# A change to a kernel

A Trainium2 kernel in raw Bass. Each change is traced through the code before it is run; then its result is given, and at the end why.

## The inputs

From the reference program:

~~~python
kernel_name = 'mk_macaron_d1_jaxref_r8_8198d4'
~~~

The reference program's inputs, by name, type and shape:

~~~text
L0_attn_x: float32 [2, 1024, 256]
L0_attn_Wq: float32 [256, 256]
L0_attn_bq: float32 [256]
L0_attn_Wk: float32 [256, 64]
L0_attn_bk: float32 [64]
L0_attn_Wv: float32 [256, 64]
L0_attn_bv: float32 [64]
L0_attn_Wo: float32 [256, 256]
L0_attn_bo: float32 [256]
L0_ffn_w_gate: float32 [256, 1024]
L0_ffn_w_up: float32 [256, 1024]
L0_ffn_w_down: float32 [1024, 256]
~~~

## The kernel

This version passes the check below. Parts that the changes do not touch are left out, as marked.

~~~python
import concourse.bass as bass
from concourse import mybir
from collections import namedtuple
from contextlib import ExitStack
F32 = mybir.dt.float32
F32R = mybir.dt.float32r
BF16 = mybir.dt.bfloat16
ALU = mybir.AluOpType
ACT = mybir.ActivationFunctionType
P = 128
EPS = 1e-5
ROPE_BASE = 10000.0
# ... lines 13 to 22 left out
Programs = namedtuple("Programs", "tensor scalar vector gpsimd sync")
# ... lines 24 to 45 left out
class Region:
    def __init__(self, nc, at):
        self.nc, self.at = nc, at
# ... lines 49 to 57 left out
class Homes:
    def __init__(self, usual, homes):
        self.usual, self.homes = usual, homes
# ... lines 61 to 64 left out
def banks(nc, groups):
    with ExitStack() as listed:
        return [[listed.enter_context(nc.psum_tensor(name, shape, F32)) for name, shape in group] for group in groups]
class NormedChunks:
    def __init__(self, nc, ctx, tag, x, ident, N, keep_all=False, region=None, xt_ps=None):
        self.keep_all = keep_all
        _, self.TILES, self.C = x.shape
        self.x, self.ident, self.N = x, ident, N
        self.TPC = N // P
        self.KT = self.C // P
        TPC, C, KT = self.TPC, self.C, self.KT
        def sb(name, shape, dt):
            if region is not None:
                return region.take(f"{tag}_{name}", shape, dt)
            return ctx.enter_context(nc.sbuf_tensor(f"{tag}_{name}", shape, dt))
        def sem(name):
            return ctx.enter_context(nc.semaphore(f"{tag}_{name}"))
        self.stats = sb("stats", [P, TPC, 6], F32)
        kept = self.TILES if keep_all else TPC
        self.mean_var = sb("mean_var", [P, kept, 2], F32)
        self.var_eps = sb("var_eps", [P, kept], F32)
        self.rstd = sb("rstd", [P, kept], F32)
        self.minus_half = sb("minus_half", [P, TPC], F32)
        self.xn = sb("xn", [P, TPC, C], F32)
        self.xt_hi = sb("xt_hi", [P, KT, N], F32R)
        self.xt_lo = sb("xt_lo", [P, KT, N], F32R)
        self.xt_ps = xt_ps if xt_ps is not None else ctx.enter_context(nc.psum_tensor(f"{tag}_xt_ps", [P, KT, N], F32))
        self.passed = sem("passed")
        self.stats_step = sem("stats_step")
        self.stats_ready = sem("stats_ready")
        self.var_ready = sem("var_ready")
        self.rstd_ready = sem("rstd_ready")
        self.xn_ready = sem("xn_ready")
        self.xt_done = sem("xt_done")
        self.hi_ready = sem("xt_hi_ready")
        self.lo_ready = sem("xt_lo_ready")
        self.xt_used = sem("xt_used")
# ... lines 102 to 105 left out
    def statistics(self, dve, c):
# ... lines 107 to 110 left out
        for t in range(self.TPC):
            wait_apart(dve, self.stats_step, c * self.TPC + t + 1, self.passed)
            last = dve.bn_aggr(self.mean_var[:, self.kept(c, t), :].rearrange("p a c -> p (a c)"),
                               self.stats[:, t, :])
        last.then_inc(self.stats_ready, 1)
    def exponents(self, pool):
        pool.memset(self.minus_half[:], -0.5).then_inc(self.var_ready, 1)
    def inverse_deviation(self, pool, c):
        wait_apart(pool, self.stats_ready, c + 1, self.passed)
        tiles = self.kept(c, 0, self.TPC)
        pool.tensor_scalar(self.var_eps[:, tiles], self.mean_var[:, tiles, 1], EPS, None, ALU.add).then_inc(self.var_ready, 1)
# ... lines 122 to 129 left out
    def transpose(self, pe, c):
        for t in range(self.TPC):
            pe.wait_ge(self.xn_ready, c * self.TPC + t + 1)
            for k in range(self.KT):
                last = pe.transpose(self.xt_ps[:, k, t * P:(t + 1) * P], self.xn[:, t, k * P:(k + 1) * P],
                                    self.ident[:])
        last.then_inc(self.xt_done, 1)
# ... lines 137 to 149 left out
    def products(self, pe, c, k, weights, banks, first_use):
        for n, (w_part, xt, ready) in enumerate(((0, self.xt_hi, self.hi_ready), (1, self.xt_hi, None),
                                                 (0, self.xt_lo, self.lo_ready))):
            if first_use and ready is not None:
                pe.wait_ge(ready, c * self.KT + k + 1)
            for w, bank in zip(weights, banks):
                last = pe.matmul(bank, w[w_part], xt[:, k, :], start=(k == 0 and n == 0), stop=(k == self.KT - 1 and n == 2))
        return last
XLoads = namedtuple("XLoads", "pieces ident_ready ident_bf raw")
class WeightLoads:
    def __init__(self, nc, ctx, tag, loads):
        self.loads = loads
        self.loaded = [ctx.enter_context(nc.semaphore(f"{tag}_loaded{n}")) for n in range(len(loads))]
        self.hi_ready = ctx.enter_context(nc.semaphore(f"{tag}_w_hi_ready"))
        self.ready = ctx.enter_context(nc.semaphore(f"{tag}_w_ready"))
# ... lines 165 to 168 left out
    def low_parts(self, dve, n):
        _, _, read, hi, lo = self.loads[n]
        dve.wait_ge(self.hi_ready, n + 1)
        dve.tensor_tensor(lo, read, hi.bitcast(F32), ALU.subtract).then_inc(self.ready, 1)
# ... lines 173 to 179 stand in the diff
    wg, wu, wd = weights
    BLKS = wd[0].shape[1]
    J = 4
    N = 512
    TPC = N // P
    CHUNKS = TILES // TPC
    SPARSIFY_STEPS = 10
    assert BLKS == 2 and CHUNKS >= 3
    def sb(name, shape, dt):
        if joined:
            return joined.region.take(f"{tag}_{name}", shape, dt)
        return ctx.enter_context(nc.sbuf_tensor(f"{tag}_{name}", shape, dt))
    def pb(name, shape, dt=F32):
        return ctx.enter_context(nc.psum_tensor(f"{tag}_{name}", shape, dt))
    def sem(name):
        return ctx.enter_context(nc.semaphore(f"{tag}_{name}"))
    normed = joined.normed if joined else NormedChunks(nc, ctx, tag, x, ident, N)
# ... lines 197 to 204 left out
    tilt = sb("tilt", [P, N], BF16)
    rank = sb("rank", [P, J, N], BF16)
    hs = sb("hs", [P, J, N], F32)
    hs_hi = sb("hs_hi", [P, BLKS, J, N], F32R)
# ... lines 209 to 215 stand in the diff
    dve_step = sem("dve_step")
    hs_ready = sem("hs_ready")
    hi_ready = sem("hi_ready")
    lo_ready = sem("lo_ready")
    hs_free = sem("hs_free")
    y_done = sem("y_done")
    y_added = sem("y_added")
    stored = sem("stored")
# ... lines 224 to 228 left out
    def tensor(pe):
        def gate_up(c, blk, j, first):
            i = j % 2
            if first and j == 1 and joined:
# ... lines 233 to 247 stand in the diff
            pe.wait_ge(lo_ready, n)
            for t in range(TPC):
                rows = slice(t * P, (t + 1) * P)
                for m, (hp, wp) in enumerate(((hs_hi, wd[0]), (hs_hi, wd[1]), (hs_lo, wd[0]))):
                    last = pe.matmul(y_ps[:, t, :], hp[:, blk, j, rows], wp[:, blk, j, :],
                                     start=(blk == 0 and j == 0 and m == 0 and t % 2 == 0),
                                     stop=(blk == BLKS - 1 and j == J - 1 and m == 2),
                                     skip_group_check=True)
            if j == J - 1:
                last.then_inc(hs_free, 1)
                if blk == BLKS - 1:
                    pe.drain().then_inc(y_done, 1)
        def stage(c, blk, hidden=True, multiply=True, first=False, more=True):
            for j in range(J):
                if hidden:
                    gate_up(c, blk, j, first)
                    if blk == 1 and j == 1 and more:
                        normed.transpose(pe, c + 1)
                    if joined and c == 0:
                        joined.project(pe, blk, j)
                if multiply:
                    down(c - 1, blk, j)
        pe.sem_inc(hs_free, BLKS)
# ... lines 271 to 276 left out
        stage(0, 0, multiply=False, first=True)
        if first_loads:
            pe.wait_ge(w_loads.ready, 4)
        stage(0, 1, multiply=False)
# ... lines 281 to 288 left out
        stage(CHUNKS, 0, hidden=False)
        stage(CHUNKS, 1, hidden=False)
    def scalar(act):
        def high_part(c, blk, j):
            if j == 0:
                act.wait_ge(hs_free, c * BLKS + blk + 1)
            act.wait_ge(hs_ready, (c * BLKS + blk) * J + j + 1)
            act.activation(hs_hi[:, blk, j, :], hs[:, j, :], ACT.Copy).then_inc(hi_ready, 1)
        def stage(c, blk, hidden=True, sparse=True, more=True):
            for j in range(J):
                n = (c * BLKS + blk) * J + j + 1
                turn = hidden and more and blk == 1 and j == J - 1
# ... lines 301 to 308 stand in the diff
                if hidden:
                    act.activation(silu[:, j % 2, :], gu[j % 2][0][:], ACT.Silu).then_inc(silu_ready, 1)
                if sparse and j == J - 1:
                    high_part(*before(c, blk), 0)
                if hidden:
                    act.wait_ge(h_ready, n)
                    act.activation(a[:, blk, j, :], h[:, blk, j, :], ACT.Abs).then_inc(abs_ready, 1)
            if sparse:
                for j in range(1, J):
                    high_part(*before(c, blk), j)
# ... lines 319 to 327 left out
        stage(0, 0, sparse=False)
# ... lines 329 to 334 left out
        stage(CHUNKS, 0, hidden=False)
    def vector(dve):
        def sparsify(c, blk, part):
# ... lines 338 to 343 left out
            if part == 0:
                dve.wait_ge(abs_ready, (b + 1) * J)
# ... lines 346 to 352 left out
            if part == 2:
# ... lines 354 to 358 left out
                dve.wait_ge(hi_ready, b * J)
                dve.wait_ge(lo_ready, b * J)
            for j in {2: (0,), 3: (1, 2, 3)}.get(part, ()):
                keep(c, blk, j)
        def keep(c, blk, j):
            op, bound = (ALU.is_le, 0.0) if j % 2 else (ALU.is_ge, 1.0)
            dve.wait_ge(dve_step, (c * BLKS + blk) * SPARSIFY_STEPS + 7 + j)
            dve.scalar_tensor_tensor(out=hs[:, j, :], in0=rank[:, j, :], scalar=bound, in1=h[:, blk, j, :],
                                     op0=op, op1=ALU.mult).then_inc(hs_ready, 1)
        def add_down(c):
            dve.wait_ge(y_done, c + 1)
            rows = x[:, bass.ds(c * TPC, TPC), :].rearrange("p t c -> p (t c)")
            dve.scalar_tensor_tensor(out=rows, in0=y_ps[:].rearrange("p t c -> p (t c)"), scalar=0.5, in1=rows,
# ... lines 372 to 385 stand in the diff
                    if j == 1:
                        if first_loads and isinstance(c, int) and c == 0:
                            dve.wait_ge(x_loaded[1], 16)
                        if joined:
                            joined.tiles_ready(dve, c + 1)
                        normed.statistics(dve, c + 1)
                    if j == J - 1:
                        normed.normalise(dve, c + 1)
                if j in extra:
                    w_loads.low_parts(dve, extra[j])
                if joined and isinstance(c, int) and c == 0:
                    joined.fill(dve, blk, j)
        if first_loads:
            dve.wait_ge(x_loaded[0], 16)
        if not joined:
            normed.statistics(dve, 0)
            if first_loads:
                w_loads.low_parts(dve, 0)
            normed.normalise(dve, 0)
            if first_loads:
                w_loads.low_parts(dve, 1)
# ... lines 407 to 420 stand in the diff
        for part in range(3):
            sparsify(CHUNKS - 1, 1, part)
            if part == 0:
                add_down(CHUNKS - 2)
        for j in range(1, J):
            keep(CHUNKS - 1, 1, j)
            last_low_part(j - 1)
        last_low_part(J - 1)
        add_down(CHUNKS - 1)
    def gpsimd(pool):
        def low_parts(c, blk):
            pool.wait_ge(hs_free, c * BLKS + blk + 1)
            for j in range(J):
                pool.wait_ge(hi_ready, (c * BLKS + blk) * J + j + 1)
# ... lines 435 to 452 left out
    def sync(sp):
# ... lines 454 to 460 left out
        if out_rows is not None:
            for c in range(0, CHUNKS):
                sp.wait_ge(y_added, c + 1)
                sp.dma_start(out_rows[:, bass.ds(c * TPC, TPC), :],
                             x[:, bass.ds(c * TPC, TPC), :]).then_inc(stored, 16)
            sp.wait_ge(stored, CHUNKS * 16)
        else:
            sp.wait_ge(y_added, CHUNKS)
    return Programs(tensor, scalar, vector, gpsimd, sync)
def qkv_phase(nc, x, ident, w_raw, raw_loaded, bias_cols, bv_row, cos_t, sin_t, q_rows, k_rows, v, group_rows):
    N = 512
    B_T = x.shape[1] * P
    CHUNKS = B_T // N
    QM = 2
    UNITS = QM + 1
    _, KVH, _, HD = v.shape
    KV = KVH * HD
    with ExitStack() as ctx:
        def sb(name, shape, dt):
            return ctx.enter_context(nc.sbuf_tensor(f"qkv_{name}", shape, dt))
        def pb(name, shape, dt=F32):
            return ctx.enter_context(nc.psum_tensor(f"qkv_{name}", shape, dt))
        def sem(name):
            return ctx.enter_context(nc.semaphore(f"qkv_{name}"))
        normed = NormedChunks(nc, ctx, "qkv", x, ident, N, keep_all=True)
        TPC, KT = normed.TPC, normed.KT
# ... lines 487 to 510 left out
        PARTS = 3
        stored = group_rows.stored
        block = ctx.enter_context(nc.Block())
        @block.tensor
        def _(pe):
            def units(c, first=False, more=True):
                for u in range(UNITS):
# ... lines 518 to 522 left out
                    for k in range(KT):
                        cols = [slice((2 * u + which) * P, (2 * u + which + 1) * P) for which in range(2)]
                        last = normed.products(pe, c, k, [[part[:, k, col] for part in (w_hi, w_lo)] for col in cols],
# ... lines 526 to 531 left out
            def values(c):
                col = 2 * UNITS * P
                for t in range(TPC):
                    rows = slice(t * P, (t + 1) * P)
                    n = 0
                    for k in range(KT):
                        for ws, xs in ((w_hi, normed.xt_hi), (w_lo, normed.xt_hi), (w_hi, normed.xt_lo)):
                            last = pe.matmul(v_ps[:, t, :], xs[:, k, rows], ws[:, k, col:col + KV],
# ... lines 540 to 629 left out
        def _(pool):
            def add_turned(c, u):
                pool.wait_ge(by_ready, c * UNITS + u + 1)
                pool.tensor_tensor(turned[:, u, :], by_cos[:, u, :], by_sin[:, u, :], ALU.add).then_inc(turned_ready, 1)
# ... lines 634 to 652 left out
        def _(sp):
# ... lines 654 to 657 left out
            def store(c):
                tokens = bass.ds(c * N, N)
                for u in range(UNITS):
                    for part, ready in enumerate((hi_ready, mid_ready, lo_ready)):
                        rows = (q_rows[u * P:(u + 1) * P, PARTS * part:PARTS * (part + 1), tokens] if u < QM
                                else k_rows[:, part::PARTS, tokens])
                        src = parts[:rows.shape[0], u, part, :]
                        sp.wait_ge(ready, c * UNITS + u + 1)
                        sp.dma_start(rows, src[:, None, :].to_broadcast([rows.shape[0], PARTS, N]))\
                          .then_inc(stored[u][part], 16)
# ... lines 668 to 675 left out
            group_rows.wait_stored(sp, CHUNKS)
            sp.wait_ge(v_ready, CHUNKS)
class GroupRows:
    LOADS = 2
    def __init__(self, nc, ctx, q_rows, k_rows, T, HD):
        HEADS, KVH = q_rows.shape[0] // HD, k_rows.shape[0] // HD
        self.T, self.KVH, self.QPK, self.ROWS = T, KVH, HEADS // KVH, q_rows.shape[1] * HD
        self.q_groups = q_rows.rearrange("(g i d) r t -> g (d r) i t", i=self.QPK, d=HD)
        self.k_groups = k_rows.rearrange("(g d) r t -> g (d r) t", d=HD)
        self.at = {}
        def sb(name, shape):
            tiles = []
            for e in range(2):
                self.at[f"{name}{e}"] = next_free(nc)
                tiles.append(ctx.enter_context(nc.sbuf_tensor(f"{name}{e}", shape, BF16)))
            return tiles
        self.mq, self.sq = sb("mq", [P, self.QPK, T]), sb("sq", [P, self.QPK, T])
        self.mk, self.sk = sb("mk", [P, T]), sb("sk", [P, T])
        self.filled = ctx.enter_context(nc.semaphore("rows_filled"))
        self.m_loaded = [ctx.enter_context(nc.semaphore(f"m_loaded{e}")) for e in range(2)]
        self.stored = [[ctx.enter_context(nc.semaphore(f"rows_stored{u}_{part}")) for part in range(3)] for u in range(3)]
    def wait_stored(self, sp, chunks):
        for sems in self.stored:
            for sem in sems:
                sp.wait_ge(sem, 16 * chunks)
# ... lines 701 to 710 left out
    def load_m(self, sp, g):
        e, b, head = g % 2, g // self.KVH, g % self.KVH
        tokens = slice(b * self.T, (b + 1) * self.T)
        sp.dma_start(self.mq[e][:self.ROWS], self.q_groups[bass.ds(head, 1), :, :, tokens]
                     .rearrange("g r i t -> r (g i) t")).then_inc(self.m_loaded[e], 16)
# ... lines 716 to 722 stand in the diff
        self.QC = T // N
        self.HEADS = C // HD
        self.PER_K = P // HD
        KT = self.KT
        assert QPK * 32 == P and KT == 2 and TILES * P == 2 * T
        tokens = TILES * P
        def sem(name):
            return ctx.enter_context(nc.semaphore(f"out_{name}"))
        at = late.at
        self.num = late.take("out_num", [P, KT, tokens], F32)
        self.at_lo = late.take("out_at_lo", [P, KT, tokens], F32R, over=at)
        at = late.at
        self.den = late.take("out_den", [P, KT, tokens], F32)
        self.at_hi = late.take("out_at_hi", [P, KT, tokens], F32R, over=at)
# ... lines 737 to 748 stand in the diff
        self.lo_ready = sem("lo_ready")
        self.last_inverted = sem("last_inverted")
        self.last_quotient = sem("last_quotient")
        self.last_hi_ready = sem("last_hi_ready")
        self.last_lo_ready = sem("last_lo_ready")
        self.y_done = sem("y_done")
        self.y_added = sem("y_added")
        self.EARLY = [(0, k, qc) for qc in range(self.QC) for k in range(KT)] + [(1, 0, qc) for qc in range(self.QC)]
        self.PIECES = 4
        self.PIECE = N // self.PIECES
    def direct(self, g):
        return g // self.KVH == 1 and g % self.KVH >= self.KVH // 2
    def stores(self, g):
        return sum(2 * self.QPK if self.direct(n) else self.QPK + 1 for n in range(g % 2, g + 1, 2))
    def wait_stored(self, engine, g, qc):
        engine.wait_ge(self.stored[g % 2][qc], 16 * self.stores(g))
    def columns(self, b, qc):
# ... lines 766 to 783 stand in the diff
                for qc in range(self.QC):
                    self.wait_stored(dve, g, qc)
        first = self.QC * self.HEADS
# ... lines 787 to 804 stand in the diff
        pool.wait_ge(self.quotient_ready, n + 1)
        pool.tensor_copy(hi, num).then_inc(self.hi_ready, 1)
        pool.wait_ge(self.hi_ready, n + 1)
        pool.tensor_tensor(self.at_lo[:, k, cols], num, hi.bitcast(F32), ALU.subtract).then_inc(self.lo_ready, 1)
    def split_weights(self, pool):
        pool.wait_ge(self.wo_loaded, 16)
        pool.tensor_copy(self.wo[0][:], self.wo_raw[:]).then_inc(self.wo_hi_ready, 1)
        pool.wait_ge(self.wo_hi_ready, 1)
        pool.tensor_tensor(self.wo[1][:], self.wo_raw[:], self.wo[0][:].bitcast(F32), ALU.subtract).then_inc(self.wo_lo_ready, 1)
    def last_invert(self, dve, qc, piece):
# ... lines 815 to 818 left out
        part = self.den[:, 1, at:at + self.PIECE]
        dve.reciprocal(part, part).then_inc(self.last_inverted, 1)
    def last_split(self, dve, qc):
        cols = self.columns(1, qc)
        num, hi = self.num[:, 1, cols], self.at_hi[:, 1, cols]
        dve.wait_ge(self.last_inverted, self.PIECES * (qc + 1))
        dve.tensor_tensor(num, num, self.den[:, 1, cols], ALU.mult).then_inc(self.last_quotient, 1)
        dve.wait_ge(self.last_quotient, qc + 1)
        dve.tensor_copy(hi, num).then_inc(self.last_hi_ready, 1)
        dve.wait_ge(self.last_hi_ready, qc + 1)
        dve.tensor_tensor(self.at_lo[:, 1, cols], num, hi.bitcast(F32), ALU.subtract).then_inc(self.last_lo_ready, 1)
    def project(self, pe, pair):
        b, qc = divmod(pair // 2, self.QC)
# ... lines 832 to 836 left out
        if pair >= 2:
            pe.wait_ge(self.y_added, pair - 1)
        for half in range(2):
            rows = slice((2 * pair + half) * P, (2 * pair + half + 1) * P)
            n = 0
            for k in range(self.KT):
                for at, wo in ((self.at_hi, self.wo[0]), (self.at_hi, self.wo[1]), (self.at_lo, self.wo[0])):
                    last = pe.matmul(self.y_ps[pair % 2][:, half, :], at[:, k, rows], wo[:, k, :],
                                     start=(half == 0 and n == 0), stop=(n == 3 * self.KT - 1), skip_group_check=True)
                    n += 1
        last.then_inc(self.y_done, 1)
    def add(self, dve, pair, x_biased):
        dve.wait_ge(x_biased, 2 * pair + 2)
        dve.wait_ge(self.y_done, pair + 1)
        rows = self.x[:, 2 * pair:2 * pair + 2, :].rearrange("p t c -> p (t c)")
        dve.tensor_tensor(rows, self.y_ps[pair % 2][:].rearrange("p t c -> p (t c)"), rows, ALU.add).then_inc(self.y_added, 1)
def attention_programs(nc, ctx, group_rows, v, region, s_ps, m_ps, o_ps, output, normed, ident_bf, x, bo_row, T, HD):
# ... lines 854 to 856 left out
    KVH = v.shape[1]
    B = x.shape[1] * P // T
    GROUPS = B * KVH
    QPK = group_rows.QPK
    KB = T // P
    N = 512
    QC = T // N
    TPC = N // P
# ... lines 865 to 867 left out
    for qc in range(QC):
        full = [(kb, 0, N, 0) for kb in range(TPC * qc)]
        ends = [(TPC * qc + i, i * P, N - i * P, i * P) for i in range(TPC)]
        joined = (ends[3][0], ends[3][1], P, 0)
# ... lines 872 to 880 left out
    MU = len(M_UNITS)
# ... lines 882 to 887 left out
    S_BANKS = 3
# ... lines 889 to 933 left out
    def sem(name):
        return ctx.enter_context(nc.semaphore(f"att_{name}"))
# ... lines 936 to 943 left out
    sums = [sb(f"sums{qc}", [P, N], F32) for qc in range(QC)]
# ... lines 945 to 949 left out
    shift_loaded = [sem(f"shift_loaded{i}") for i in range(QC)]
# ... lines 951 to 960 left out
    masked = sem("masked")
    pv_done = sem("pv_done")
    o_taken = sem("o_taken")
# ... lines 964 to 973 stand in the diff
            kind, count = bank_user(g, i)
            if kind == "max":
                count = min(count, GROUPS * MU)
            if count <= 0:
                return
            pe.wait_ge(m_taken if kind == "max" else shift_t_ready, count)
        def m_item(g, i):
            kind, number = ITEMS[i]
            bank = i % M_BANKS
            if kind == "turn":
                if g == 0 and number:
                    return
                pe.wait_ge(shift_ready, QC * g + 1 - number)
                wait_bank(g, i)
                for t in range(TPC):
                    last = pe.transpose(t_ps[bank][:, t * P:(t + 1) * P],
                                        shift[number][:, t, :, :].rearrange("p h s -> p (h s)"), ident_bf[:])
                last.then_inc(t_done, 1)
# ... lines 992 to 998 left out
        def s_head(g, u, h):
# ... lines 1000 to 1008 left out
            for kb, q0, w, at in pieces:
                last = pe.matmul(s_ps[(u * QPK + h) % S_BANKS][:, at:at + w], sk[g % 2][:, kb * P:(kb + 1) * P],
                                 sq[g % 2][:, h, qc * N + q0:qc * N + q0 + w], start=True, stop=True)
            last.then_inc(s_done, 1)
        def value_unit(g, u):
# ... lines 1014 to 1017 left out
            if u in CHUNK_FIRST:
                pe.wait_ge(o_taken, QC * g + qc)
# ... lines 1020 to 1022 left out
            for kb, q0, w, at in pieces:
                for h in range(QPK):
                    last = pe.matmul(o_ps[32 * h:32 * (h + 1), q0:q0 + w], vs[g % 2][:, kb, :],
                                     probs[u % len(probs)][:, h, at:at + w],
                                     start=(u in CHUNK_FIRST), stop=(u in CHUNK_LAST), skip_group_check=True)
            last.then_inc(pv_done, 1)
        def group(g):
            groups_left = GROUPS - 1 - g
            for u in range(SU):
# ... lines 1032 to 1041 left out
                if g == LAST and u in PAIR_AFTER:
                    if PAIR_AFTER[u] == 0:
                        pe.wait_ge(m_taken, GROUPS * MU)
                        pe.wait_ge(shift_t_ready, GROUPS * QC)
# ... lines 1046 to 1057 left out
    def vector(dve):
        def m_unit(g, m):
# ... lines 1060 to 1063 left out
            if kc == t // TPC:
                dve.tensor_tensor_reduce(out=scratch[bank][:, :n], in0=m_ps[bank][:, :n], in1=causal[:, N - n:], scale=1.0,
                                         scalar=LOWEST, op0=ALU.add, op1=ALU.max, accum_out=top_of).then_inc(m_taken, 1)
            else:
                dve.tensor_reduce(top_of, m_ps[bank][:, :n], mybir.AxisListType.X, ALU.max).then_inc(m_taken, 1)
        def join_maxima(g, qc):
            dve.wait_ge(m_taken, g * MU + (MU if qc else MU_HALF))
            dve.wait_ge(shift_ready, QC * g + qc)
# ... lines 1072 to 1098 left out
    def scalar(act):
# ... lines 1100 to 1106 left out
        def take_shift(g, qc):
            act.wait_ge(t_done, QC * g + qc + 1)
# ... lines 1109 to 1111 left out
        def take_sums(g, qc):
            act.wait_ge(pv_done, g * SU + CHUNK_LAST[qc] + 1 + len(probs))
            if g:
                output.wait_stored(act, g - 1, qc)
            act.activation(sums[qc][:], o_ps[:], ACT.Copy).then_inc(o_taken, 1)
# ... lines 1117 to 1119 left out
        def group(g):
            for u in range(SU):
                for h in range(QPK):
                    if u + AHEAD < SU:
                        exponentials(g, u + AHEAD, h)
                    elif g < LAST:
                        exponentials(g + 1, u + AHEAD - SU, h)
                    if h == 0 and u:
                        chunk_end(g, u - 1)
                    elif h == 0 and g:
                        chunk_end(g - 1, SU - 1)
                if u in TURN_AT and g < LAST:
# ... lines 1132 to 1137 stand in the diff
                exponentials(0, u, h)
        take_shift(0, 1)
        for g in range(GROUPS):
            group(g)
    def gpsimd(pool):
# ... lines 1143 to 1148 left out
        def stage_values(g):
            b, head = g // KVH, g % KVH
            pool.tensor_copy(vs[g % 2][:, :, 0:HD], v[:, head, b * KB:(b + 1) * KB, :]).then_inc(v_staged, 1)
        def add_bias(g):
            tile = x[:, g:g + 1, :].rearrange("p a c -> p (a c)")
            pool.tensor_tensor(tile, tile, bo[:], ALU.add).then_inc(x_biased, 1)
        def split_maxima(g, qc):
            pool.wait_ge(top_ready, 2 * (QC * g + qc + 1))
            pool.tensor_tensor(shift[qc][:, :, :, 1], top[:], shift[qc][:, :, :, 0], ALU.subtract)\
                .then_inc(shift_ready, 1)
        def group(g):
# ... lines 1160 to 1162 left out
            for u in DIAGONAL:
                if u == SU - 1 and g < LAST:
                    split_maxima(g + 1, 1)
                mask(g, u)
                if u == CHUNK_LAST[0] and g < LAST:
# ... lines 1168 to 1173 stand in the diff
                        normed.inverse_deviation(pool, 0)
        pool.memset(causal[:], 0.0).then_inc(masks_ready, 1)
        pool.wait_ge(masks_ready, 1)
        pool.affine_select(out=causal[:, N - P:], in_=causal[:, N - P:], compare_op=ALU.is_ge, fill=MASKED, base=0,
# ... lines 1178 to 1182 left out
        for e in range(2):
            pool.memset(vs[e][:, :, HD:2 * HD], 1.0).then_inc(ones_ready, 1)
        pool.wait_ge(ones_ready, 4)
        stage_values(0)
# ... lines 1187 to 1193 stand in the diff
    def sync(sp):
        LOADS = group_rows.LOADS
        load_m = group_rows.load_m
        def copy_s(g):
# ... lines 1198 to 1201 left out
        def load_shift(g, qc):
            sp.wait_ge(shift_t_ready, QC * g + qc + 1)
            for h in range(QPK):
                sp.dma_start(sq[g % 2][ROWS:ROWS + SHIFT, h, qc * N:(qc + 1) * N],
# ... lines 1206 to 1212 stand in the diff
            load_m(sp, g + 2)
        def group(g):
            if g < LAST:
                sp.wait_ge(s_done, QPK * SU * g)
                copy_s(g + 1)
                load_shift(g + 1, 0)
# ... lines 1219 to 1229 stand in the diff
        copy_s(0)
# ... lines 1231 to 1243 stand in the diff
        if (blk, j) == (0, 0):
            output.add(dve, 4, x_biased)
        if (blk, j) == (0, 1):
            output.add(dve, 5, x_biased)
            output.last_invert(dve, 1, 0)
        if (blk, j) == (0, 2):
            for piece in range(1, output.PIECES):
# ... lines 1251 to 1263 stand in the diff
    HID = w_gate.shape[1]
    KT, BLKS, J = C // P, HID // 512, 4
    FIRST = 512 // P
    KV = bv.shape[0]
    KVH = KV // HD
    with ExitStack() as ctx:
        def sb(name, shape, dt, on=ctx):
            return on.enter_context(nc.sbuf_tensor(name, shape, dt))
# ... lines 1272 to 1275 left out
        wg = [sb(f"wg_{n}", [P, KT, BLKS, J, P], F32R) for n in parts]
        wu = [sb(f"wu_{n}", [P, KT, BLKS, J, P], F32R) for n in parts]
        wd = [sb(f"wd_{n}", [P, BLKS, J, C], F32R) for n in parts]
        x_rows = x_in.rearrange("b (t p) c -> p (b t) c", p=P)
# ... lines 1280 to 1285 stand in the diff
        qkv_raw = sb("qkv_raw", [P, KT, w_qkv.shape[1]], F32, until_qkv)
        with ExitStack() as in_ffn1:
            raw_g, raw_u = (sb(f"raw_{n}", [P, BLKS, KT, 512], F32, in_ffn1) for n in ("g", "u"))
            raw_d = sb("raw_d", [P, BLKS, J, C], F32, in_ffn1)
            loads = []
            for b in range(BLKS):
                for w, raw, (hi, lo) in ((w_gate, raw_g, wg), (w_up, raw_u, wu)):
# ... lines 1293 to 1297 left out
            x_loads = XLoads([(x[:, :FIRST], x_rows[:, :FIRST]), (x[:, FIRST:], x_rows[:, FIRST:])],
                             ctx.enter_context(nc.semaphore("ident_ready")), ident_bf,
# ... lines 1300 to 1306 left out
        N = FIRST * P
        s_ps, m_ps, (o_ps,) = banks(nc, [[(f"att_s_ps{i}", [P, N]) for i in range(3)], [(f"att_m_ps{i}", [P, N]) for i in range(4)],
                                         [("att_o_ps", [P, N])]])
        _, out_ps, _ = banks(nc, [[(f"out_unused{i}", [P, N]) for i in range(5)],
                                  [(f"out_y_ps{i}", [P, 2, C]) for i in range(2)], [("out_unused5", [P, N])]])
        (gate0, up0, gate1), (xt_ps,), (y_ps,), (up1,) = banks(nc, [[("ffn2_gate0", [P, N]), ("ffn2_up0", [P, N]), ("ffn2_gate1", [P, N])],
                                                                    [("ffn2_xt_ps", [P, KT, N])], [("ffn2_y_ps", [P, FIRST, C])],
                                                                    [("ffn2_up1", [P, N])]])
        hole = Region(nc, bottom)
        m_hole, s_hole = Region(nc, group_rows.at["mq0"]), Region(nc, group_rows.at["sq0"])
        normed = NormedChunks(nc, ctx, "ffn2", x, ident, N, xt_ps=xt_ps,
                              region=Homes(hole, {"ffn2_xn": m_hole, "ffn2_xt_hi": m_hole, "ffn2_xt_lo": s_hole}))
        late_hole = Region(nc, hole.at)
# ... lines 1320 to 1332 stand in the diff
def rope_tables(T, B, HD):
    import numpy as np
    inverse = (1.0 / np.float32(ROPE_BASE) ** (np.arange(0, HD, 2, dtype=np.float32) / np.float32(HD))).astype(np.float32)
    angles = np.outer(np.arange(T, dtype=np.float32), inverse).astype(np.float32)
    cos = np.repeat(np.cos(angles), 2, axis=1).T
    sin = np.repeat(np.sin(angles), 2, axis=1).T * np.tile(np.array([[-1.0], [1.0]], np.float32), (HD // 2, 1))
    return (np.ascontiguousarray(np.tile(cos, (P // HD, B)), dtype=np.float32),
# ... lines 1340 to 1342 left out
def kernel(**inputs):
# ... lines 1344 to 1348 left out
    B, T, C = x.shape
    HD = 8
# ... lines 1351 to 1366 left out
~~~

## The check

Each version is built for the chip and then run in the instruction-level simulator with its race detector on. The run must end, and the outputs must be finite and agree with the reference within bounds. A version can fail by a data race, a semaphore race, a deadlock, NaN or inf, wrong values, a read of memory that it has not written, or a refusal by the build. The simulator fills memory that was never written with NaN and refuses most reads of bytes that still belong to an earlier tile.

## Change 1, to the kernel above

~~~diff
--- before.py
+++ after.py
@@ -173,7 +173,7 @@
     def load(self, sp, n):
         dram, tile, *_ = self.loads[n]
         sp.dma_start(tile, dram).then_inc(self.loaded[n], 16)
-Joined = namedtuple("Joined", "normed region gu y_ps take_bank project fill tiles_ready")
+Joined = namedtuple("Joined", "normed region gu y_ps take_bank y_free project fill tiles_ready")
 def ffn_programs(nc, ctx, tag, x, weights, ident, first_loads=None, out_rows=None, joined=None):
     _, TILES, C = x.shape
     KT = C // P
@@ -209,7 +209,8 @@
     hs_lo = sb("hs_lo", [P, BLKS, J, N], F32R)
     gu = joined.gu if joined else [[pb(f"{w}{i}", [P, N]) for w in ("gate", "up")] for i in range(2)]
     y_ps = joined.y_ps if joined else pb("y_ps", [P, TPC, C])
-    gu_done = sem("gu_done")
+    gate_done = sem("gate_done")
+    up_done = sem("up_done")
     silu_ready = sem("silu_ready")
     h_ready = sem("h_ready")
     abs_ready = sem("abs_ready")
@@ -233,15 +234,23 @@
                 joined.take_bank(pe)
             if not (first and j < 2):
                 pe.wait_ge(h_ready, (c * BLKS + blk) * J + j - 1)
-            for k in range(KT):
-                last = normed.products(pe, c, k, [[part[:, k, blk, j, :] for part in w] for w in (wg, wu)],
-                                       [ps[:] for ps in gu[i]], first_use=(blk == 0 and j == 0))
-                if k == KT - 1:
-                    last.then_inc(gu_done, 1)
-                elif k == 0 and blk == BLKS - 1 and j == J - 1:
-                    last.then_inc(normed.xt_used, 1)
+            if blk == BLKS - 1 and j == J - 1:
+                for k in range(KT):
+                    last = normed.products(pe, c, k, [[part[:, k, blk, j, :] for part in w] for w in (wg, wu)],
+                                           [ps[:] for ps in gu[i]], first_use=False)
+                    if k == 0:
+                        last.then_inc(normed.xt_used, 1)
+                last.then_inc(up_done, 1)
+            else:
+                for w, ps in zip((wg, wu), gu[i]):
+                    for k in range(KT):
+                        last = normed.products(pe, c, k, [[part[:, k, blk, j, :] for part in w]], [ps[:]],
+                                               first_use=(blk == 0 and j == 0 and w is wg))
+                    last.then_inc(gate_done if w is wg else up_done, 1)
         def down(c, blk, j):
             if blk == 0 and j == 0:
+                if joined and c == 0:
+                    joined.y_free(pe)
                 pe.wait_ge(y_added, c)
             n = (c * BLKS + blk) * J + j + 1
             pe.wait_ge(hi_ready, n)
@@ -301,8 +310,10 @@
                 if turn:
                     act.wait_ge(normed.xt_used, c + 1)
                     normed.high_parts(act, c + 1, 0)
-                if hidden:
-                    act.wait_ge(gu_done, n)
+                if hidden and blk == BLKS - 1 and j == J - 1:
+                    act.wait_ge(up_done, n)
+                elif hidden:
+                    act.wait_ge(gate_done, (c * BLKS + blk) * J - c + j + 1)
                 if turn:
                     for k in range(1, KT):
                         normed.high_parts(act, c + 1, k)
@@ -372,14 +383,15 @@
                                      op0=ALU.mult, op1=ALU.add).then_inc(y_added, 1)
         def stage(c, blk, hidden=True, sparse=True, add=True, more=True, extra={}):
             for j in range(J):
-                if blk == 0 and j == 0 and add:
-                    add_down(c - 2)
                 if hidden:
                     if blk == 1 and j == J - 1 and more:
                         for k in range(KT):
                             normed.low_parts(dve, c + 1, k)
+                    dve.wait_ge(up_done, (c * BLKS + blk) * J + j + 1)
                     dve.wait_ge(silu_ready, (c * BLKS + blk) * J + j + 1)
                     dve.tensor_tensor(h[:, blk, j, :], gu[j % 2][1][:], silu[:, j % 2, :], ALU.mult).then_inc(h_ready, 1)
+                if blk == 1 and j == J - 1 and add:
+                    add_down(c - 1)
                 if sparse:
                     sparsify(*before(c, blk), j)
                 if blk == 0 and more and hidden:
@@ -407,14 +419,14 @@
             for k in range(KT):
                 normed.low_parts(dve, 0, k)
         stage(0, 0, sparse=False, add=False, extra={0: 2, 1: 3, 2: 4, 3: 5} if first_loads else {})
-        stage(0, 1)
-        stage(1, 0, add=False)
+        stage(0, 1, add=False)
+        stage(1, 0)
         stage(1, 1)
         for c in range(2, CHUNKS - 1):
             stage(c, 0)
             stage(c, 1)
         stage(CHUNKS - 1, 0, more=False)
-        stage(CHUNKS - 1, 1, more=False)
+        stage(CHUNKS - 1, 1, add=False, more=False)
         def last_low_part(j):
             dve.wait_ge(hi_ready, (CHUNKS * BLKS - 1) * J + j + 1)
             dve.tensor_tensor(hs_lo[:, 1, j, :], hs[:, j, :], hs_hi[:, 1, j, :].bitcast(F32), ALU.subtract).then_inc(lo_ready, 1)
@@ -716,7 +728,7 @@
         sp.dma_start(self.mk[e][:self.ROWS], self.k_groups[bass.ds(head, 1), :, tokens]
                      .rearrange("g r t -> r (g t)")).then_inc(self.m_loaded[e], 16)
 class Output:
-    def __init__(self, nc, ctx, late, hole, x, wo_rows, KVH, QPK, HD, T, N, y_banks):
+    def __init__(self, nc, ctx, late, hole, x, wo_rows, inverse_rows, KVH, QPK, HD, T, N, y_banks):
         self.x, self.wo_rows, self.KVH, self.QPK, self.HD, self.T, self.N = x, wo_rows, KVH, QPK, HD, T, N
         _, TILES, C = x.shape
         self.KT = C // P
@@ -737,12 +749,14 @@
         self.wo = [late.take(f"wo_{n}", [P, KT, C], F32R) for n in ("hi", "lo")]
         self.wo_raw = hole.take("wo_raw", [P, KT, C], F32)
         self.den_rows = hole.take("out_den_rows", [self.HEADS * self.QC + self.PER_K * self.QC, N], F32)
+        self.inverse_rows = inverse_rows
         self.y_ps = y_banks
         self.wo_loaded = sem("wo_loaded")
         self.wo_hi_ready = sem("wo_hi_ready")
         self.wo_lo_ready = sem("wo_lo_ready")
         self.stored = [[sem(f"stored{e}_{qc}") for qc in range(self.QC)] for e in range(2)]
         self.inverted = sem("inverted")
+        self.inverse_stored = sem("inverse_stored")
         self.spread_done = [sem(f"spread_done{b}") for b in range(2)]
         self.quotient_ready = sem("quotient_ready")
         self.hi_ready = sem("hi_ready")
@@ -766,18 +780,19 @@
         return slice(b * self.T + qc * self.N, b * self.T + (qc + 1) * self.N)
     def den_row(self, b, k, qc):
         return (qc * self.HEADS + k * self.PER_K) if b == 0 else (self.QC * self.HEADS + qc * self.PER_K)
-    def store(self, sp, sums, g, qc):
+    def store(self, queue, sums, g, qc, numerators=True, denominators=True):
         b, head = g // self.KVH, g % self.KVH * self.QPK
         k, first = head // self.PER_K, head % self.PER_K
         cols, HD, stored = self.columns(b, qc), self.HD, self.stored[g % 2][qc]
         for h in range(self.QPK):
             rows = slice((first + h) * HD, (first + h + 1) * HD)
-            sp.dma_start(self.num[rows, k, cols], sums[qc][32 * h:32 * h + HD]).then_inc(stored, 16)
-            if self.direct(g):
-                sp.dma_start(self.den[rows, k, cols], sums[qc][32 * h + HD:32 * h + 2 * HD]).then_inc(stored, 16)
+            if self.direct(g) and denominators:
+                queue.dma_start(self.den[rows, k, cols], sums[qc][32 * h + HD:32 * h + 2 * HD]).then_inc(stored, 16)
+            if numerators:
+                queue.dma_start(self.num[rows, k, cols], sums[qc][32 * h:32 * h + HD]).then_inc(stored, 16)
         if not self.direct(g):
             row = self.den_row(b, k, qc) + first
-            sp.dma_start(self.den_rows[row:row + self.QPK], sums[qc][HD:P:32]).then_inc(stored, 16)
+            queue.dma_start(self.den_rows[row:row + self.QPK], sums[qc][HD:P:32]).then_inc(stored, 16)
     def invert(self, dve, b, piece):
         if piece == 0:
             for g in ((self.KVH - 2, self.KVH - 1) if b == 0 else (self.KVH + self.KVH // 2 - 2, self.KVH + self.KVH // 2 - 1)):
@@ -787,18 +802,24 @@
         rows = self.den_rows[0:first] if b == 0 else self.den_rows[first:first + self.QC * self.PER_K]
         part = rows[:, piece * self.PIECE:(piece + 1) * self.PIECE]
         dve.reciprocal(part, part).then_inc(self.inverted, 1)
+    def store_inverse(self, sp, b):
+        sp.wait_ge(self.inverted, self.PIECES * (b + 1))
+        first = self.QC * self.HEADS
+        rows = slice(0, first) if b == 0 else slice(first, first + self.QC * self.PER_K)
+        count = rows.stop - rows.start
+        sp.dma_start(self.inverse_rows[rows], self.den_rows[rows][:, None, :].to_broadcast([count, self.HD, self.N]))\
+          .then_inc(self.inverse_stored, 16)
     def spread(self, sp, b):
-        sp.wait_ge(self.inverted, self.PIECES * (b + 1))
+        sp.wait_ge(self.inverse_stored, 16 * (b + 1))
         for n, k, qc in self.EARLY:
             if n == b:
                 row = self.den_row(b, k, qc)
-                for d in range(self.HD):
-                    sp.dma_start(self.den[d:P:self.HD, k, self.columns(b, qc)], self.den_rows[row:row + self.PER_K])\
-                      .then_inc(self.spread_done[b], 16)
+                sp.dma_start(self.den[:, k, self.columns(b, qc)],
+                             self.inverse_rows[row:row + self.PER_K].rearrange("h d n -> (h d) n")).then_inc(self.spread_done[b], 16)
     def split(self, pool, n):
         b, k, qc = self.EARLY[n]
         chunks = len([c for c in self.EARLY if c[0] == b])
-        pool.wait_ge(self.spread_done[b], 16 * self.HD * chunks)
+        pool.wait_ge(self.spread_done[b], 16 * chunks)
         cols = self.columns(b, qc)
         num, hi = self.num[:, k, cols], self.at_hi[:, k, cols]
         pool.tensor_tensor(num, num, self.den[:, k, cols], ALU.mult).then_inc(self.quotient_ready, 1)
@@ -964,10 +985,11 @@
     passed = sem("passed")
     x_biased = sem("x_biased")
     LAST = GROUPS - 1
+    WEIGHTS_AT = 2
     PAIR_AFTER = {1: 0, 2: 1, 5: 2, 6: 3}
     TURN_AFTER = 7
-    INVERT = {GROUPS // 2 + 2: 0, GROUPS // 2 + 5: 1}
-    INVERT_AT = (24, 30, 36, 42)
+    INVERT = {GROUPS // 2 + 2: 0, GROUPS // 2 + 6: 1}
+    INVERT_AT = (6, 12, 18, 24)
     SPLIT = {GROUPS // 2 + 3: (0, 1), GROUPS // 2 + 4: (2, 3), GROUPS // 2 + 6: (4, 5)}
     def tensor(pe):
         def wait_bank(g, i):
@@ -1132,6 +1154,8 @@
                     take_shift(g + 1, TURN_AT.index(u))
             if g == LAST:
                 chunk_end(g, SU - 1)
+                act.wait_ge(o_taken, QC * GROUPS)
+                output.store(act, sums, g, QC - 1, numerators=False)
         take_shift(0, 0)
         for u in range(AHEAD):
             for h in range(QPK):
@@ -1168,6 +1192,8 @@
                     split_maxima(g + 1, 0)
                 if u == CHUNK_LAST[0]:
                     add_bias(g)
+                    if g == WEIGHTS_AT + 1:
+                        output.split_weights(pool)
                     for n in SPLIT.get(g, ()):
                         output.split(pool, n)
                     if g == LAST:
@@ -1187,7 +1213,6 @@
         normed.exponents(pool)
         for qc in range(QC):
             split_maxima(0, qc)
-        output.split_weights(pool)
         pool.wait_ge(bo_loaded, 16)
         for g in range(GROUPS):
             group(g)
@@ -1206,7 +1231,7 @@
                              shift_t[qc][h * SHIFT:(h + 1) * SHIFT, :]).then_inc(shift_loaded[qc], 16)
         def store_sums(g, qc):
             sp.wait_ge(o_taken, QC * g + qc + 1)
-            output.store(sp, sums, g, qc)
+            output.store(sp, sums, g, qc, denominators=(g, qc) != (LAST, QC - 1))
         def next_m(g):
             sp.wait_ge(s_loaded[g % 2], 16 * LOADS * (g // 2 + 1))
             sp.wait_ge(m_done, MU * (g + 1))
@@ -1219,11 +1244,15 @@
             store_sums(g, 0)
             if g < LAST:
                 load_shift(g + 1, 1)
+            if g + 1 in INVERT:
+                output.store_inverse(sp, INVERT[g + 1])
             if g + 3 < GROUPS:
                 next_m(g + 1)
-            store_sums(g, 1)
+            if g == WEIGHTS_AT:
+                sp.dma_start(output.wo_raw[:], output.wo_rows).then_inc(output.wo_loaded, 16)
             if g + 1 in INVERT:
                 output.spread(sp, INVERT[g + 1])
+            store_sums(g, 1)
         sp.dma_start(bo[:], bo_row.partition_broadcast(P)).then_inc(bo_loaded, 16)
         load_m(sp, 1)
         sp.wait_ge(group_rows.filled, 8)
@@ -1231,13 +1260,14 @@
         load_shift(0, 0)
         load_shift(0, 1)
         next_m(0)
-        sp.dma_start(output.wo_raw[:], output.wo_rows).then_inc(output.wo_loaded, 16)
         for g in range(GROUPS):
             group(g)
     def take_bank(pe):
         pe.wait_ge(o_taken, GROUPS * QC)
+    def y_free(pe):
+        pe.wait_ge(output.y_added, len(PAIR_AFTER) * B)
     def project(pe, blk, j):
-        pair = {(0, 0): 4, (0, 1): 5, (1, 0): 6, (1, 2): 7}.get((blk, j))
+        pair = {(0, 0): 4, (0, 1): 5, (1, 1): 6, (1, 3): 7}.get((blk, j))
         if pair is not None:
             output.project(pe, pair)
     def fill(dve, blk, j):
@@ -1251,13 +1281,13 @@
                 output.last_invert(dve, 1, piece)
         if (blk, j) == (0, 3):
             output.last_split(dve, 1)
-        if (blk, j) == (1, 0):
+        if (blk, j) == (1, 1):
             output.add(dve, 6, x_biased)
-        if (blk, j) == (1, 2):
+        if (blk, j) == (1, 3):
             output.add(dve, 7, x_biased)
     def tiles_ready(dve, c):
         dve.wait_ge(output.y_added, TPC // 2 * (c + 1))
-    return Programs(tensor, scalar, vector, gpsimd, sync), (take_bank, project, fill, tiles_ready)
+    return Programs(tensor, scalar, vector, gpsimd, sync), (take_bank, y_free, project, fill, tiles_ready)
 def build(nc, x_in, w_qkv, bias_cols, bv, w_o, bo, w_gate, w_up, w_down, cos_t, sin_t, out, HD=8, SPLIT=9):
     B, T, C = x_in.shape
     TILES = B * T // P
@@ -1280,6 +1310,7 @@
         out_rows = out.rearrange("b (t p) c -> p (b t) c", p=P)
         q_rows = nc.dram_tensor("q_rows", [C, SPLIT, B * T], BF16).ap()
         k_rows = nc.dram_tensor("k_rows", [KV, SPLIT, B * T], BF16).ap()
+        inverse_rows = nc.dram_tensor("inverse_rows", [3 * P // 4, HD, FIRST * P], F32).ap()
         bottom = next_free(nc)
         qkv_raw_loaded = ctx.enter_context(nc.semaphore("qkv_raw_loaded"))
         until_qkv = ctx.enter_context(ExitStack())
@@ -1320,13 +1351,13 @@
         att_region = Region(nc, above)
         late_at = nc.sbuf_usable_end // 32 * 32 - 4 * (2 * KT * TILES * P + 2 * KT * C)
         late = Region(nc, late_at)
-        output = Output(nc, ctx, late, hole, x, w_o.rearrange("(k p) n -> p k n", p=P), KVH, C // HD // KVH, HD, T, N, out_ps)
-        attention, (take_bank, project, fill, tiles_ready) = attention_programs(
+        output = Output(nc, ctx, late, hole, x, w_o.rearrange("(k p) n -> p k n", p=P), inverse_rows, KVH, C // HD // KVH, HD, T, N, out_ps)
+        attention, (take_bank, y_free, project, fill, tiles_ready) = attention_programs(
             nc, ctx, group_rows, v, att_region, s_ps, m_ps, o_ps, output, normed, ident_bf, x, bo, T, HD)
         assert att_region.at <= late_at
         hs_hole = Region(nc, group_rows.at["mq1"])
         homes = Homes(s_hole, {**dict.fromkeys(("ffn2_silu", "ffn2_rank", "ffn2_both_low", "ffn2_tilt"), late_hole), "ffn2_hs": hs_hole})
-        joined = Joined(normed, homes, [[gate0, up0], [gate1, up1]], y_ps, take_bank, project, fill, tiles_ready)
+        joined = Joined(normed, homes, [[gate0, up0], [gate1, up1]], y_ps, take_bank, y_free, project, fill, tiles_ready)
         ffn2 = ffn_programs(nc, ctx, "ffn2", x, (wg, wu, wd), ident, out_rows=out_rows, joined=joined)
         assert late_hole.at <= group_rows.at["mq0"] and s_hole.at <= late_at
         run(nc, ctx, attention, ffn2)
~~~

### Trace

1. Hunks in order.
 - `Joined` gains `y_free`.
 - `gu_done` becomes `gate_done` and `up_done`.
 - `gate_up` finishes the gate bank and then the up bank, except at the last unit of a chunk.
 - `down` calls `y_free`.
 - ACT and DVE waits follow the new semaphores.
 - `add_down` moves from (c, 0, 0) to (c, 1, 3), and the `add=` flags change.
 - `Output` gains `inverse_rows` and `inverse_stored`. `store` gets a queue and two flags. `store_inverse` is new, and `spread` reads DRAM.
 - `INVERT`, `INVERT_AT` and `WEIGHTS_AT` change.
 - ACT stores the last denominators.
 - `split_weights` and the `wo_raw` load move into groups.
 - The SP order in `group` changes.
 - `project` and `fill` move to (1, 1) and (1, 3).
 - A DRAM tensor of [96, 8, 512] F32 is added.

2. Semaphore counts. BLKS=2 and J=4, so `gate_done` gets 7 increments per chunk and `up_done` gets 8. The ACT wait is `(c * BLKS + blk) * J - c + j + 1`. At (0,0,0) it is 1, at (0,1,2) it is 7, at (1,0,0) it is 8-1+0+1=8, and at (1,1,2) it is 14. Chunk 1 delivers increments 8 to 14, so these agree. At (c,1,3) ACT waits `up_done` n=8c+8, which is right.

3. Does Silu read a bank that PE is writing? Gate and up are separate [P, 512] F32 tensors of 2 KiB, one bank each. The Trainium skill's PSUM page makes collisions a matter of bank and quadrant, so reading gate while PE writes up is clean. Overwriting gate or `silu[:, j % 2]` needs h of j-2. PE takes `h_ready` before either product, and `gate_done` follows that wait. DVE waits for both `up_done` and `silu_ready`.

4. xt buffers. `first_use` is set only for wg at (0,0), whose products run over both k, hi and lo, before wu starts, so wu reads ready data. At (c,1,3) k=0 covers both banks before `xt_used`, and the k=1 high part waits for `up_done`. `start` still occurs at k=0, n=0 for each bank.

5. `add_down`. With TILES=16, CHUNKS=4. Calls are stage(1,1): 0, stage(2,1): 1, the tail: 2 and then 3. Each happens once, in order. Can (c,1,3) block? It waits y_done c, which comes from down(c-1,1,3), issued after gate_up(c,1,3). That gate_up needs h of (c,1,1), already issued by DVE. The hs of (c-1,1) was kept during stage(c,0), and the ACT and Pool parts follow it independently. The down work closes without later DVE work. down(c,0,0) waits y_added c, and add_down(c-1) supplies the c-th.

6. `y_free`. Banks: attention s 0-2, m 3-6, o 7; out_y at 5 and 6; ffn2 y at 5-6. The wait is 4*2=8 output adds. Pair 7 is projected at PE (0,1,3) and added in DVE fill (1,3). The down is in PE stage(1,0), after it. Project 7 needs y_added 6, given at fill (0,1). There is no cycle, and the bank hand-over is explicit. `tiles_ready` needs 4, 6, 8 at stages (0,0), (1,0), (2,0); adds done by then are 5 or more, then 8 and 8.

7. Inverse through DRAM. HEADS=32, PER_K=16, QC=2: 64+32=96 rows, equal to 3*128/4. The b=0 rows are 0:64 and the b=1 rows 64:96. The source is [count, 8 repeated, 512], and the destination names each element once. Reading 16 rows as "(h d) n" gives 128 partitions with p=8h+d, which matches `rows = slice((first + h) * HD, ...)`. DRAM write to read is held by `inverse_stored` 16 and then 32; the DMA page demands a completion wait, and this is one. `spread_done[b]` gets one 16 per chunk: 64 and 32, as waited.

8. Does SP stall in a cycle? With GROUPS=16, INVERT={10:0, 14:1}. SP group(9) waits for inverted 4 before next_m(10) and store_sums(9,1). The DVE use of `INVERT_AT` is left out; reading it as group 10, items up to 24, the m units there are for group 10. load_m(10) was issued in SP group(7), and load_shift(10,1) precedes the stall. ACT take_sums(10,0) needs stored(9,0), already issued. Only take_sums(10,1), at the end of group 10, needs store_sums(9,1). The inversion finishes half way through some 48 units, so the stall clears. Old positions up to 42 would have been tighter; the new ones are earlier.

9. Group 14: Pool's split(4), at CHUNK_LAST[0], needs spread_done[1], which needs SP group(13), which needs DVE item 24 in group 14. Is a Pool mask needed before item 24? The chunk shapes give 3 units for qc 0 and 7 for qc 1, with `full` being four undiagonal pieces. If those come first, PE passes u=3..6 without new masks, and about five items per unit puts item 24 in about the fifth unit of its items. split_maxima(15,0) is issued before the split and needs MU_HALF units of group 15. The order of units and the item pacing are in omitted lines; what is printed shows no cycle, but this is the thin place. The alternative reading, DVE at group 13, is looser.

10. `stored` for (15,1). ACT issues 4 denominator DMAs and SP issues 4 numerator DMAs, 8 in all, equal to `2 * self.QPK`. A wait for stores(15) is the full total, so the mix of queues cannot satisfy it early. Earlier increments of stored[1][1] are complete, because take_sums(14,1) waits stored(13,1). Both queues read `sums[1]` after `o_taken` 32. The exact last_invert wait is omitted.

11. Weights. `wo_raw` loads in SP group(2), after next_m(3), and Pool waits `wo_loaded` in group 3. Nothing before that load needs Pool's group 3 tail. PE first reads wo in the last group. The hole bytes of `wo_raw` and `den_rows` are later reused by ffn2 silu. The den_rows read completes before spread_done[1], then Pool's splits, Pool's group 15 masks, PE, and `gate_done` reach ACT. That orders the reuse.

12. Operands. ACT and SP may start DMAs, F32 stays F32, and no PSUM is touched by DMA. `inverse_rows` is an `.ap()`. Three more semaphore names are live at most; the total cannot be formed here.

13. Weighing. No printed line yields a race or a wrong count. The riskiest new access is ffn2's first write of y_ps over out_y banks, closed by `pe.wait_ge(output.y_added, len(PAIR_AFTER) * B)`. The remaining risk is a stall cycle at group 14, and after it the two-queue increments. The forecast is a pass.

Verdict before the run: it passes the check (chance of passing: 79 in 100).

### Result

The version passed the check. It also gave the right result on a Trainium2 chip.

## Why change 1 passed

A near version failed with a data race:

~~~text
PsumBankConflict: PSUM bank conflict (core 0): PE WRITE(ffn2_y_ps) and the earlier DVE READ(out_y_ps1) both use PSUM bank 6, partitions 0-31, and nothing orders them: the earlier instruction is DVE instruction #1738 and engine PE is only synchronized with DVE instructions through #1733.
Prior Instruction I-12392 : DVE TensorTensor wait:S[out_y_done]>=8 out=[dt.float32@x_set+3584:[[4096, 128], [1, 512]]] in=[dt.float32@out_y_ps1_set:[[512, 128], [1, 512]], dt.float32@x_set+3584:[[4096, 128], [1, 512]]] op=AluOpType.add  update:S[out_y_added]++1
[cut]
~~~

From that version to this one (the hunks that bear on the fault; 3 others are left out):

~~~diff
--- before.py
+++ after.py
@@ -250,4 +250,6 @@
         def down(c, blk, j):
             if blk == 0 and j == 0:
+                if joined and c == 0:
+                    joined.y_free(pe)
                 pe.wait_ge(y_added, c)
             n = (c * BLKS + blk) * J + j + 1
@@ -1263,4 +1265,6 @@
     def take_bank(pe):
         pe.wait_ge(o_taken, GROUPS * QC)
+    def y_free(pe):
+        pe.wait_ge(output.y_added, len(PAIR_AFTER) * B)
     def project(pe, blk, j):
         pair = {(0, 0): 4, (0, 1): 5, (1, 1): 6, (1, 3): 7}.get((blk, j))
~~~

The weak place is the hand-over of PSUM bank 6 from `out_y_ps1` to `ffn2_y_ps`. The change moves `output.add(dve, 7, x_biased)` from `(1, 2)` to `(1, 3)`. In DVE's stage (0,1), fill comes last in each turn, so the add now follows `normed.low_parts(dve, c + 1, k)` and the `h` product of j=3.

PE's `down(0, 0, 0)` runs in stage(1,0), j=0. There `gate_up` waits for `h_ready` 7 and chunk 1's low parts, both earlier on DVE than the moved add. `pe.wait_ge(y_added, c)` is FFN's own semaphore with value 0. Before the change, the low-part wait covered the add at `(1, 2)`.

The near version lacks `joined.y_free(pe)`. Its message names that pair: DVE #1738, the add waiting `out_y_done` 8, and a PE write ordered only through #1733, likely the last low part. The passing version waits for `len(PAIR_AFTER) * B` = 4*2 = 8 increments of `output.y_added`; the eighth comes from the add of pair 7. That add depends on projection 7, issued earlier on PE, so the wait closes no cycle.

The rule comes from the message, and the PSUM skill page agrees: different engines touching one bank and quadrant must be ordered.

The trace in hindsight. The forecast was right. Step 6 decided it and step 13 named the closing line: 8 output adds before the first down product. Neither step says why the old waits no longer cover pair 7.

Step 8 is false in "take_sums(10,1), at the end of group 10": `chunk_end(g - 1, SU - 1)` puts it in ACT's group(11), at u=0, h=0, and that only loosens the stall.

Step 8's "some 48 units" and step 9's 3 and 7 units and five items per unit rested on left-out lines. The pass settles their stall doubts for this build, and step 10's omitted `last_invert` wait raised no report.

To carry over. When an evacuation of a PSUM bank is moved later on its engine, recheck which wait orders it before the bank's next writer. A wait on an earlier instruction of that engine no longer covers it.
